# A change to a kernel

A Trainium2 kernel in Tile for eight cores. Each change is traced through the code before it is run; then its result is given, and at the end why.

## The inputs

From the reference program:

~~~python
kernel_name = 'mk_seq_preln_d1_jaxref_r8_80a1b8'
~~~

The reference program's inputs, by name, type and shape, before any split over the cores:

~~~text
L0_attn_x: bfloat16 [8, 512, 128]
L0_attn_Wq: bfloat16 [128, 128]
L0_attn_bq: bfloat16 [128]
L0_attn_Wk: bfloat16 [128, 128]
L0_attn_bk: bfloat16 [128]
L0_attn_Wv: bfloat16 [128, 128]
L0_attn_bv: bfloat16 [128]
L0_attn_Wo: bfloat16 [128, 128]
L0_attn_bo: bfloat16 [128]
L0_ffn_Wr: bfloat16 [8, 128]
L0_ffn_br: bfloat16 [8]
L0_ffn_W1: bfloat16 [8, 512, 128]
L0_ffn_b1: bfloat16 [8, 512]
L0_ffn_W2: bfloat16 [8, 128, 512]
L0_ffn_b2: bfloat16 [8, 128]
L0_ffn_gamma: bfloat16 [128]
L0_ffn_beta: bfloat16 [128]
~~~

## The kernel

This version passes the check below. Lines that stand in the diff are not repeated here, as marked.

~~~python
import contextlib
import numpy as np
import concourse.bass as bass
import concourse.tile as tile
from concourse import mybir
F32 = mybir.dt.float32
BF = mybir.dt.bfloat16
I32 = mybir.dt.int32
U32 = mybir.dt.uint32
ALU = mybir.AluOpType
AF = mybir.ActivationFunctionType
AX = mybir.AxisListType
ET = mybir.EngineType
PSUM = bass.MemoryType.PSUM
# ... lines 15 to 21 stand in the diff
        "L0_attn_x": (m, None, None),
        "L0_ffn_W1": (m, None, None),
# ... lines 24 to 29 stand in the diff
    I = {k[3:]: v for k, v in ins.items()}
    x = I["attn_x"]
    V, G, A, T = nc.vector, nc.gpsimd, nc.scalar, nc.tensor
    tab = np.zeros((128, 280), np.float32)
    tab[:, 0:128] = np.eye(128)
    for p in range(128):
        tab[p, 128 + 8 * (p // 8):128 + 8 * (p // 8) + 8] = 1.0
        tab[p, 256 + p // 8] = 1.0
        tab[p, 272:280] = np.arange(8)
    tab_d = nc.inline_tensor(tab, name="tabd")
# ... lines 40 to 58 stand in the diff
        cst = cp.tile([128, 280], F32, name="cst")
# ... lines 60 to 66 stand in the diff
        W1s = cp.tile([128, 4, 128], BF, name="W1s")
        nc.sync.dma_start(out=W1s[:], in_=I["ffn_W1"][0].rearrange("(fi p) d -> p fi d", p=128))
        W2s = cp.tile([128, 512], BF, name="W2s")
        nc.sync.dma_start(out=W2s[:], in_=I["ffn_W2"][0])
        b1r = cp.tile([4, 128], BF, name="b1r")
        nc.sync.dma_start(out=b1r[:], in_=I["ffn_b1"][0].rearrange("(fi p) -> fi p", p=128))
        def bcast(name, ap, n):
            t = cp.tile([128, n], BF, name=name)
            nc.sync.dma_start(out=t[:], in_=ap.partition_broadcast(128))
            return t
        bvB = bcast("bvB", I["attn_bv"][:], 128)
        boB = bcast("boB", I["attn_bo"][:], 128)
        wr = cp.tile([8, 128], BF, name="wr")
        nc.sync.dma_start(out=wr[:], in_=I["ffn_Wr"][:, :])
        br = cp.tile([8, 1], BF, name="br")
        nc.sync.dma_start(out=br[:], in_=I["ffn_br"][:].rearrange("(p o) -> p o", o=1))
        b2p = cp.tile([128, 128], BF, name="b2p")
        G.memset(b2p[:], 0.0)
        nc.sync.dma_start(out=b2p[0:8, :], in_=I["ffn_b2"][:, :])
        gammaB = bcast("gammaB", I["ffn_gamma"][:], 128)
        betaB = bcast("betaB", I["ffn_beta"][:], 128)
# ... lines 88 to 95 stand in the diff
        G.memset(onesb[:], 1.0)
        Va = cp.tile([128, 4, 16, 9], BF, name="Va")
        G.memset(Va[:], 1.0)
        mhalf = cp.tile([128, 1], F32, name="mhalf")
        G.memset(mhalf[:], -0.5)
        econst = cp.tile([128, 1], F32, name="econst")
        G.memset(econst[:], float(np.e))
        xas, rbps = [], []
        for i in range(2):
            t = cp.tile([128, 128], F32, name=f"xa{i}")
            G.memset(t[:, 127:128], 1.0)
            xas.append(t)
            t = cp.tile([128, 128], BF, name=f"rbp{i}")
            G.memset(t[:], 0.0)
# ... lines 110 to 249 stand in the diff
                        nm = wk.tile([128, 1], F32, name="snm")
# ... lines 251 to 446 stand in the diff
~~~

## The check

Each version is built for the chip and then run in the instruction-level simulator with its race detector on. The run must end, and the outputs must be finite and agree with the reference within bounds. A version can fail by a data race, a semaphore race, a deadlock, NaN or inf, wrong values, a read of memory that it has not written, or a refusal by the build. The simulator fills memory that was never written with NaN and refuses most reads of bytes that still belong to an earlier tile. Tile gives a tile its slot at its first write; tiles of one tag take their slots in the order in which the code first writes them, while other ready work may be reordered; a deadlock over slots is found when the kernel is built. The race detector takes semaphore waits and drains, with what follows from them, as order. Queue order serves between TensorE's matmuls and transposes, except in the row-tile case below; on another engine it does not order a compute instruction's write after an earlier compute instruction's read, whatever the distance. It also counts as data races, when nothing orders them, two engines on one PSUM bank and 32-partition quadrant, reads included; two matmuls from different row tiles of one tiling mode into one bank and quadrant; and two Pool instructions in which different Q7 cores both read or both write the same 16 partitions, the cores being counted from each operand's start partition. A wait on an engine's compute instruction covers its earlier compute instructions. Most reads of SBUF or PSUM bytes last written under another tensor's name are refused, padding included.

## Change 1, to the kernel above

~~~diff
--- before.py
+++ after.py
@@ -15,7 +15,6 @@
 SCALE = float(1.0 / np.sqrt(8.0))
 EPS = 1e-5
 SAFE = 60.0
-NDV = 6
 def input_shard_spec():
     m = ("core_a", "core_b", "hbm")
     return {
@@ -24,6 +23,57 @@
         "L0_ffn_W2": (m, None, None),
         "L0_ffn_b1": (m, None),
     }
+class Plan:
+    def __init__(self, bufs, t0):
+        self.bufs, self.t0, self.tasks = bufs, t0, []
+    def add(self, eng, dur, fn, deps=(), prio=0, alloc=None):
+        engs = (eng,) if isinstance(eng, str) else eng
+        durs = (dur,) if isinstance(dur, (int, float)) else dur
+        t = dict(engs=engs, durs=durs, fn=fn, deps=list(deps), prio=prio, alloc=alloc, users=[], fin=None, eng=None, n=len(self.tasks))
+        self.tasks.append(t)
+        return t
+    @staticmethod
+    def lat(a, b):
+        if a == b:
+            return 0 if a == "PE" else 130
+        return 200 if a == "PE" else 180 if b == "PE" else 140
+    def run(self):
+        free = {e: self.t0 for e in ("PE", "ACT", "DVE", "POOL", "NET")}
+        held = {c: [] for c in self.bufs}
+        todo = list(self.tasks)
+        while todo:
+            best = None
+            for t in todo:
+                if any(d["fin"] is None for d in t["deps"]):
+                    continue
+                wait = list(t["deps"])
+                if t["alloc"]:
+                    h = held[t["alloc"]]
+                    if len(h) >= self.bufs[t["alloc"]]:
+                        users = h[-self.bufs[t["alloc"]]]["users"]
+                        if any(u["fin"] is None for u in users):
+                            continue
+                        wait += users
+                opt = None
+                for e, d in zip(t["engs"], t["durs"]):
+                    es = free if e == "ALL" else () if e == "NET" else (e,)
+                    s = max([self.t0] + [free[x] for x in es] + [w["fin"] + self.lat(w["eng"], e) for w in wait])
+                    if opt is None or s + d < opt[1]:
+                        opt = (s, s + d, e)
+                key = (opt[0], t["prio"], t["n"])
+                if best is None or key < best[0]:
+                    best = (key, t, opt)
+            assert best is not None, [t["n"] for t in todo]
+            _, t, (s, f, e) = best
+            t["fin"], t["eng"], t["start"] = f, e, s
+            for x in (list(free) if e == "ALL" else (e,)):
+                free[x] = f
+            if t["alloc"]:
+                held[t["alloc"]].append(t)
+            todo.remove(t)
+        self.end = max(free.values())
+        for t in sorted(self.tasks, key=lambda t: (t["start"], t["n"])):
+            t["fn"](t)
 def kernel(tc, ins, outs):
     nc = tc.nc
     out = outs[0]
@@ -40,19 +90,16 @@
     with contextlib.ExitStack() as st:
         cp = st.enter_context(tc.tile_pool(name="const", bufs=1))
         wk = st.enter_context(tc.tile_pool(name="work", bufs=2))
-        wk3 = st.enter_context(tc.tile_pool(name="work3", bufs=3))
-        wp = st.enter_context(tc.tile_pool(name="wprob", bufs=3))
-        scp = st.enter_context(tc.tile_pool(name="scp", bufs=2, space=PSUM))
-        hpp = st.enter_context(tc.tile_pool(name="hpp", bufs=1, space=PSUM))
+        wk3 = st.enter_context(tc.tile_pool(name="work3", bufs=4))
+        wp = st.enter_context(tc.tile_pool(name="wprob", bufs=8))
+        scp = st.enter_context(tc.tile_pool(name="scp", bufs=3, space=PSUM))
+        hpp = st.enter_context(tc.tile_pool(name="hpp", bufs=2, space=PSUM))
         mip = st.enter_context(tc.tile_pool(name="mip", bufs=1, space=PSUM))
         pvp = st.enter_context(tc.tile_pool(name="pvp", bufs=1, space=PSUM))
         yp = st.enter_context(tc.tile_pool(name="yp", bufs=1, space=PSUM))
-        def sct():
-            return scp.tile([128, 2, 512], F32, name="sc", tag="sc")
-        def hpt(name, shape=(128, 512), dt=F32):
-            return hpp.tile(list(shape), dt, name=name, tag="h")
-        def mit(name, shape=(128, 512), dt=F32):
-            return mip.tile(list(shape), dt, name=name, tag="m")
+        pools = {"s": scp, "h": hpp, "m": mip, "v": pvp, "y": yp}
+        def pt_(cls, name, shape=(128, 512), dt=F32):
+            return pools[cls].tile(list(shape), dt, name=name, tag=cls)
         A.preload_act_table_set("natural_log_exp_and_others")
         x_sb = cp.tile([128, 4, 128], BF, name="x_sb")
         nc.sync.dma_start(out=x_sb[:], in_=x[0].rearrange("(p c) d -> p c d", p=128))
@@ -60,7 +107,7 @@
         nc.scalar.dma_start(out=cst[:], in_=tab_d[:, :])
         wsm = cp.tile([128, 4, 128], BF, name="wsm")
         for i, n in enumerate(["Wq", "Wk", "Wv", "Wo"]):
-            (nc.sync if i < 2 else nc.scalar).dma_start(out=wsm[:, i, :], in_=I["attn_" + n][:, :])
+            (nc.sync if i == 0 else nc.scalar).dma_start(out=wsm[:, i, :], in_=I["attn_" + n][:, :])
         bqk = cp.tile([128, 2], BF, name="bqk")
         nc.sync.dma_start(out=bqk[:, 0:1], in_=I["attn_bq"][:].rearrange("(p o) -> p o", o=1))
         nc.sync.dma_start(out=bqk[:, 1:2], in_=I["attn_bk"][:].rearrange("(p o) -> p o", o=1))
@@ -88,8 +135,11 @@
         identf = cst[:, 0:128]
         hmask = cst[:, 256:272]
         iota8 = cst[:, 272:280]
-        Kz = cp.tile([128, 16, 512], BF, name="Kz")
-        V.memset(Kz[:, NDV:, :], 0.0)
+        warm = cp.tile([128, 512], BF, name="warm")
+        V.memset(warm[:], 0.0)
+        pd = pt_("y", "pd")
+        for _ in range(11):
+            T.matmul(pd[:], lhsT=warm[:, 0:128], rhs=warm[:], start=True, stop=True)
         epst = cp.tile([128, 1], F32, name="epst")
         G.memset(epst[:], EPS)
         onesb = cp.tile([128, 128], BF, name="onesb")
@@ -110,140 +160,73 @@
             rbps.append(t)
         aslow = cp.tile([128, 4, 16, 8], BF, name="aslow")
         G.memset(aslow[:], 0.0)
+        Kzs = [cp.tile([128, 512], BF, name=f"Kz{h}") for h in range(16)]
         ybufs = [cp.tile([128, 128], BF, name=f"yb{c}") for c in range(4)]
         everys = [cp.tile([128, 8, 128], BF, name=f"every{c}") for c in range(4)]
-        wown = cp.tile([128, 2, 512], BF, name="wown")
+        wown = [cp.tile([128, 512], BF, name=f"wown{i}") for i in range(2)]
         W1T = cp.tile([128, 8, 512], BF, name="W1T")
         W2T = cp.tile([128, 8, 512], BF, name="W2T")
         cc = st.enter_context(tc.collective(replica_groups=[list(range(8))], shared_outs=[W1T[:], W2T[:]] + [e[:] for e in everys], sems=6))
         def share(i, dst, src):
             cc.remote_dma_broadcast_einops(dst, src, remote_sem=cc.sems[i], repeat="R p f -> S p R f")
             cc.wait_inc(cc.sems[i], 16, acquire=[dst])
+        st1 = cp.tile([128, 4, 6], F32, name="st1")
+        mv1 = cp.tile([128, 4, 2], F32, name="mv1")
+        rs1 = cp.tile([128, 4], F32, name="rs1")
+        xn = cp.tile([128, 4, 128], BF, name="xn")
         identb = cp.tile([128, 128], BF, name="identb")
-        V.tensor_copy(out=identb[:], in_=identf)
-        pw = hpt("pw", (128, 4, 128), BF)
+        bqkf = cp.tile([128, 2], F32, name="bqkf")
+        WT = cp.tile([128, 4, 128], BF, name="WT")
+        xnT = cp.tile([128, 512], BF, name="xnT")
+        for a in range(2):
+            cs = slice(2 * a, 2 * a + 2)
+            for c in (2 * a, 2 * a + 1):
+                V.bn_stats(out=st1[:, c, :], in_=x_sb[:, c, :])
+            for c in (2 * a, 2 * a + 1):
+                V.bn_aggr(out=mv1[:, c, :], in_=st1[:, c, :])
+            A.activation(rs1[:, cs], mv1[:, cs, 1], AF.Ln, bias=epst[:])
+            A.activation(rs1[:, cs], rs1[:, cs], AF.Exp, scale=-0.5)
+            if a == 0:
+                V.tensor_copy(out=identb[:], in_=identf)
+                G.tensor_copy(out=bqkf[:], in_=bqk[:])
+        pw = pt_("h", "pw", (128, 4, 128), BF)
         for i in range(4):
             T.transpose(pw[:, i, :], wsm[:, i, :], identb[:])
-        WT = cp.tile([128, 4, 128], BF, name="WT")
         A.copy(WT[:], pw[:])
-        bqkf = cp.tile([128, 2], F32, name="bqkf")
-        G.tensor_copy(out=bqkf[:], in_=bqk[:])
-        st1 = cp.tile([128, 4, 6], F32, name="st1")
-        mv1 = cp.tile([128, 4, 2], F32, name="mv1")
-        for c in range(4):
-            V.bn_stats(out=st1[:, c, :], in_=x_sb[:, c, :])
-        for c in range(4):
-            V.bn_aggr(out=mv1[:, c, :], in_=st1[:, c, :])
-        rs1 = cp.tile([128, 4], F32, name="rs1")
-        A.activation(rs1[:], mv1[:, :, 1], AF.Ln, bias=epst[:])
-        A.activation(rs1[:], rs1[:], AF.Exp, scale=-0.5)
-        xn = cp.tile([128, 4, 128], BF, name="xn")
-        for c in range(4):
-            V.tensor_scalar(out=xn[:, c, :], in0=x_sb[:, c, :], scalar1=mv1[:, c, 0:1], scalar2=rs1[:, c:c + 1], op0=ALU.subtract, op1=ALU.mult)
-        px = mit("px", (128, 512), BF)
-        for c in range(4):
-            T.transpose(px[:, c * 128:(c + 1) * 128], xn[:, c, :], identb[:])
-        xnT = cp.tile([128, 512], BF, name="xnT")
-        V.tensor_copy(out=xnT[:], in_=px[:])
-        pk = yp.tile([128, 512], F32, name="pk", tag="y")
-        T.matmul(pk[:], lhsT=WT[:, 1, :], rhs=xnT[:], start=True, stop=True)
-        pq = pvp.tile([128, 512], F32, name="pq", tag="pv")
-        T.matmul(pq[:], lhsT=WT[:, 0, :], rhs=xnT[:], start=True, stop=True)
+        for a in range(2):
+            px = pt_("hm"[a], "px", (128, 256), BF)
+            for c in (2 * a, 2 * a + 1):
+                V.tensor_scalar(out=xn[:, c, :], in0=x_sb[:, c, :], scalar1=mv1[:, c, 0:1], scalar2=rs1[:, c:c + 1], op0=ALU.subtract, op1=ALU.mult)
+                T.transpose(px[:, 128 * (c % 2):128 * (c % 2) + 128], xn[:, c, :], identb[:])
+            V.tensor_copy(out=xnT[:, 256 * a:256 * a + 256], in_=px[:])
+        pk = pt_("s", "pk")
+        pq = pt_("s", "pq")
+        for a in range(2):
+            s = slice(256 * a, 256 * a + 256)
+            T.matmul(pk[:, s], lhsT=WT[:, 1, :], rhs=xnT[:, s], start=True, stop=True)
+            T.matmul(pq[:, s], lhsT=WT[:, 0, :], rhs=xnT[:, s], start=True, stop=True)
         KT = cp.tile([128, 512], BF, name="KT")
         A.activation(KT[:], pk[:], AF.Identity, bias=bqkf[:, 1:2])
         QT = cp.tile([128, 512], BF, name="QT")
         V.tensor_scalar(out=QT[:], in0=pq[:], scalar1=bqkf[:, 0:1], scalar2=None, op0=ALU.add)
-        for h in range(NDV):
-            V.tensor_scalar(out=Kz[:, h, :], in0=KT[:], scalar1=hmask[:, h:h + 1], scalar2=None, op0=ALU.mult)
-        for h in range(NDV, 16):
-            nc.sync.dma_start(out=Kz[8 * h:8 * h + 8, h, :], in_=KT[8 * h:8 * h + 8, :])
-        xb = cp.tile([128, 4, 128], F32, name="xb")
-        G.tensor_tensor(out=xb[:], in0=x_sb[:], in1=boB[:].unsqueeze(1).to_broadcast([128, 4, 128]), op=ALU.add)
         W1p = cp.tile([128, 4, 128], BF, name="W1p")
         WrT = cp.tile([128, 8], F32, name="WrT")
         blkb = cp.tile([128, 128], BF, name="blkb")
         qsq = cp.tile([128, 2, 512], BF, name="qsq")
         unsafe_i = cp.tile([128, 1], I32, name="unsafe_i")
-        def setup():
-            pvv = mit("pvv", (128, 4, 128))
-            for c in range(4):
-                T.matmul(pvv[:, c, :], lhsT=xnT[:, c * 128:(c + 1) * 128], rhs=WT[:, 2, :], start=True, stop=True)
-            V.tensor_tensor(out=Va[:, :, :, 0:8], in0=pvv[:].rearrange("p c (h e) -> p c h e", e=8),
-                            in1=bvB[:].rearrange("p (h e) -> p h e", e=8).unsqueeze(1).to_broadcast([128, 4, 16, 8]), op=ALU.add)
-            G.tensor_tensor(out=W1p[:, :, 0:127], in0=W1s[:, :, 0:127], in1=W1s[:, :, 127:128].to_broadcast([128, 4, 127]), op=ALU.subtract)
-            pb1 = hpt("pb1", (128, 4), BF)
-            T.transpose(pb1[:], b1r[:], identb[0:4, 0:4])
-            V.tensor_copy(out=W1p[:, :, 127], in_=pb1[:])
-            yield
-            p2 = mit("p2", (128, 4, 128), BF)
-            for i in range(4):
-                T.transpose(p2[:, i, :], W2s[:, 128 * i:128 * i + 128], identb[:])
-            V.tensor_copy(out=wown[:, 1, :], in_=p2[:].rearrange("p i f -> p (i f)"))
-            share(1, W2T[:], wown[:, 1, :])
-            yield
-            p1 = hpt("p1", (128, 4, 128), BF)
-            for i in range(4):
-                T.transpose(p1[:, i, :], W1p[:, i, :], identb[:])
-            V.tensor_copy(out=wown[:, 0, :], in_=p1[:].rearrange("p i f -> p (i f)"))
-            share(0, W1T[:], wown[:, 0, :])
-            yield
-            G.tensor_copy(out=blkb[:], in_=cst[:, 128:256])
-            G.tensor_tensor(out=qsq[:, 0, :], in0=QT[:], in1=QT[:], op=ALU.mult)
-            G.tensor_tensor(out=qsq[:, 1, :], in0=KT[:], in1=KT[:], op=ALU.mult)
-            wrp = cp.tile([8, 128], F32, name="wrp")
-            wrf = cp.tile([8, 128], F32, name="wrf")
-            G.tensor_copy(out=wrf[:], in_=wr[:])
-            G.tensor_scalar(out=wrp[:, 0:127], in0=wrf[:, 0:127], scalar1=wrf[:, 127:128], scalar2=None, op0=ALU.subtract)
-            G.tensor_copy(out=wrp[:, 127:128], in_=br[:])
-            yield
-            yield
-            yield
-            yield
-            nmx = cp.tile([128, 2], F32, name="nmx")
-            for i in range(2):
-                pn = mit("pn")
-                T.matmul(pn[:], lhsT=blkb[:], rhs=qsq[:, i, :], start=True, stop=True)
-                V.reduce_max(out=nmx[:, i:i + 1], in_=pn[:], axis=AX.X)
-                yield
-            sfl = cp.tile([128, 1], BF, name="sfl")
-            V.tensor_tensor(out=nmx[:, 0:1], in0=nmx[:, 0:1], in1=nmx[:, 1:2], op=ALU.mult)
-            V.tensor_scalar(out=sfl[:], in0=nmx[:, 0:1], scalar1=(SAFE / SCALE) ** 2, scalar2=None, op0=ALU.is_le)
-            yield
-            pf = mit("pf")
-            T.matmul(pf[:, 0:1], lhsT=onesb[:], rhs=sfl[:], start=True, stop=True)
-            V.tensor_scalar(out=unsafe_i[:], in0=pf[:, 0:1], scalar1=127.5, scalar2=None, op0=ALU.is_lt)
-            pwr = hpt("pwr", (128, 8))
-            T.transpose(pwr[:], wrp[:], identf[0:8, 0:8])
-            V.tensor_copy(out=WrT[:], in_=pwr[:])
-        S = {}
-        def score(u):
-            c, p = divmod(u, 8)
-            t = sct()
-            for i in range(2):
-                for kt in range(4):
-                    T.matmul(t[:, i, kt * 128:(kt + 1) * 128], lhsT=Kz[:, 2 * p + i, kt * 128:(kt + 1) * 128], rhs=QT[:, c * 128:(c + 1) * 128], start=True, stop=True)
-            S[u] = t
-        def expo(u):
-            P = wp.tile([128, 2, 512], BF, name="P")
-            A.activation(P[:], S[u][:], AF.Exp, scale=SCALE)
-            S[u] = P
-        PV = {}
-        def pvmm(u):
-            c, p = divmod(u, 8)
-            P = S.pop(u)
-            if p == 0:
-                PV[c] = pvp.tile([128, 16, 9], F32, name="pv", tag="pv")
-            for i in range(2):
-                for kt in range(4):
-                    T.matmul(PV[c][:, 2 * p + i, :], lhsT=P[:, i, kt * 128:(kt + 1) * 128], rhs=Va[:, kt, 2 * p + i, :], start=(kt == 0), stop=(kt == 3))
-        def slow():
+        xb = cp.tile([128, 4, 128], F32, name="xb")
+        nmx = cp.tile([128, 2], F32, name="nmx")
+        wrp = cp.tile([8, 128], F32, name="wrp")
+        wrf = cp.tile([8, 128], F32, name="wrf")
+        sfl = cp.tile([128, 1], BF, name="sfl")
+        def slow(_):
             fl = nc.values_load(unsafe_i[0:1, 0:1], min_val=0, max_val=1, skip_runtime_bounds_check_because="0/1 flag")
             with tc.If(fl != 0):
                 with tc.For_i(0, 16, 1) as h:
                     Ks = wk.tile([128, 512], BF, name="sKz")
                     V.tensor_scalar(out=Ks[:], in0=KT[:], scalar1=hmask[:, bass.ds(h, 1)], scalar2=None, op0=ALU.mult)
                     for c in range(4):
-                        s = hpt("ss")
+                        s = pt_("h", "ss")
                         T.matmul(s[:], lhsT=QT[:, c * 128:(c + 1) * 128], rhs=Ks[:], start=True, stop=True)
                         m = wk.tile([128, 1], F32, name="sm")
                         V.reduce_max(out=m[:], in_=s[:], axis=AX.X)
@@ -251,196 +234,235 @@
                         V.tensor_scalar(out=nm[:], in0=m[:], scalar1=-SCALE, scalar2=None, op0=ALU.mult)
                         Ps = wk.tile([128, 512], BF, name="sP")
                         A.activation(Ps[:], s[:], AF.Exp, scale=SCALE, bias=nm[:])
-                        pt = mit("spt", (128, 4, 128), BF)
+                        pt = pt_("m", "spt", (128, 4, 128), BF)
                         for kt in range(4):
                             T.transpose(pt[:, kt, :], Ps[:, kt * 128:(kt + 1) * 128], identb[:])
                         PT = wk.tile([128, 4, 128], BF, name="sPT")
                         V.tensor_copy(out=PT[:], in_=pt[:])
-                        o = mit("so", (128, 9))
+                        o = pt_("m", "so", (128, 9))
                         for kt in range(4):
                             T.matmul(o[:], lhsT=PT[:, kt, :], rhs=Va[:, kt, bass.ds(h, 1), :].rearrange("p o k -> p (o k)"), start=(kt == 0), stop=(kt == 3))
                         r = wk.tile([128, 1], F32, name="sr")
                         V.reciprocal(r[:], o[:, 8:9])
                         V.tensor_scalar(out=aslow[:, c, bass.ds(h, 1), :].rearrange("p o k -> p (o k)"), in0=o[:, 0:8], scalar1=r[:], scalar2=None, op0=ALU.mult)
-        def rsqrt(o, var, on_act):
-            t = wk.tile([128, 1], F32, name="rst")
-            if on_act:
-                A.activation(t[:], var, AF.Ln, bias=epst[:])
-                A.activation(o, t[:], AF.Exp, scale=-0.5)
+        plan = Plan({"s": 3, "h": 2, "m": 1, "v": 1, "y": 1, "P": 8, "hs": 4}, 0)
+        add = plan.add
+        downs = []
+        EITHER, RELU, WCP = ("DVE", "ACT"), (600, 480), (335, 480)
+        H = {}
+        def ps(key, cls, *a, **k):
+            H[key] = pt_(cls, key[0] if isinstance(key, tuple) else key, *a, **k)
+            return H[key]
+        masks = []
+        for h in range(16):
+            masks.append(add("DVE", 265, lambda _, h=h: V.tensor_scalar(out=Kzs[h][:], in0=KT[:], scalar1=hmask[:, h:h + 1], scalar2=None, op0=ALU.mult), prio=-1 + h * 0.4))
+        def f_pvv(_):
+            pvv = ps("pvv", "m", (128, 4, 128))
+            for c in range(4):
+                T.matmul(pvv[:, c, :], lhsT=xnT[:, c * 128:(c + 1) * 128], rhs=WT[:, 2, :], start=True, stop=True)
+        def f_va(_):
+            V.tensor_tensor(out=Va[:, :, :, 0:8], in0=H["pvv"][:].rearrange("p c (h e) -> p c h e", e=8),
+                            in1=bvB[:].rearrange("p (h e) -> p h e", e=8).unsqueeze(1).to_broadcast([128, 4, 16, 8]), op=ALU.add)
+        t_pvv = add("PE", 264, f_pvv, prio=1, alloc="m")
+        t_va = add("DVE", 602, f_va, [t_pvv], prio=0.5)
+        t_pvv["users"] = [t_va]
+        def f_w1p(_):
+            G.tensor_tensor(out=W1p[:, :, 0:127], in0=W1s[:, :, 0:127], in1=W1s[:, :, 127:128].to_broadcast([128, 4, 127]), op=ALU.subtract)
+        def f_pb1(_):
+            pb1 = ps("pb1", "h", (128, 4), BF)
+            T.transpose(pb1[:], b1r[:], identb[0:4, 0:4])
+        def f_tr(i):
+            def f(_):
+                p = ps("pt%d" % i, "h", (128, 4, 128), BF)
+                for j in range(4):
+                    T.transpose(p[:, j, :], W1p[:, j, :] if i == 0 else W2s[:, 128 * j:128 * j + 128], identb[:])
+            return f
+        def cpy(t, out, in_):
+            if t["eng"] == "DVE":
+                V.tensor_copy(out=out, in_=in_)
             else:
-                V.tensor_scalar(out=t[:], in0=var, scalar1=EPS, scalar2=None, op0=ALU.add)
-                G.tensor_tensor(out=o, in0=t[:], in1=mhalf[:], op=ALU.pow)
-        D = {}
-        ready = []
-        def post(c, last):
-            pv = PV.pop(c)
-            rec = wk.tile([128, 16], F32, name="rec")
-            V.reciprocal(rec[:], pv[:, :, 8])
-            at = wk.tile([128, 16, 8], BF, name="at")
-            V.tensor_tensor(out=at[:], in0=pv[:, :, 0:8], in1=rec[:].unsqueeze(2).to_broadcast([128, 16, 8]), op=ALU.mult)
-            atf = at[:].rearrange("p h e -> p (h e)")
-            V.copy_predicated(atf, unsafe_i[:].to_broadcast([128, 128]), aslow[:, c].rearrange("p h e -> p (h e)"))
-            yield
-            pt = mit("pt", (128, 128), BF)
-            T.transpose(pt[:], atf, identb[:])
-            aT = wk.tile([128, 128], BF, name="aT")
-            V.tensor_copy(out=aT[:], in_=pt[:])
-            yield
-            po = mit("po", (128, 128))
-            T.matmul(po[:], lhsT=aT[:], rhs=WT[:, 3, :], start=True, stop=True)
-            x1 = wk.tile([128, 128], F32, name="x1")
-            V.tensor_tensor(out=x1[:], in0=po[:], in1=xb[:, c, :], op=ALU.add)
-            s6 = wk.tile([128, 6], F32, name="s6")
-            V.bn_stats(out=s6[:], in_=x1[:])
-            mv = wk.tile([128, 2], F32, name="mv")
-            V.bn_aggr(out=mv[:], in_=s6[:])
-            rs = wk.tile([128, 1], F32, name="rs")
-            rsqrt(rs[:], mv[:, 1:2], last)
-            if not last:
-                yield
-                yield
+                A.copy(out, in_)
+        t_w1p = add("POOL", 1105, f_w1p, prio=1)
+        t_xb = add("POOL", 990, lambda _: G.tensor_tensor(out=xb[:], in0=x_sb[:], in1=boB[:].unsqueeze(1).to_broadcast([128, 4, 128]), op=ALU.add), prio=9)
+        t_pb1 = add("PE", 13, f_pb1, prio=2, alloc="h")
+        t_pb1c = add("DVE", 70, lambda _: V.tensor_copy(out=W1p[:, :, 127], in_=H["pb1"][:]), [t_pb1], prio=2)
+        t_pb1["users"] = [t_pb1c]
+        for i in (1, 0):
+            t = add("PE", 264, f_tr(i), [t_w1p, t_pb1c] if i == 0 else [], prio=2, alloc="h")
+            t2 = add(EITHER, WCP, lambda t, i=i: cpy(t, wown[i][:], H["pt%d" % i][:].rearrange("p i f -> p (i f)")), [t], prio=2)
+            t["users"] = [t2]
+            t_sh = add("POOL", 150, lambda _, i=i: share(i, (W1T if i == 0 else W2T)[:], wown[i][:]), [t2], prio=0)
+            H["sh", i] = add("NET", 5500, lambda _: None, [t_sh])
+        t_bk = add("POOL", 230, lambda _: G.tensor_copy(out=blkb[:], in_=cst[:, 128:256]), prio=3)
+        rm = []
+        for i in range(2):
+            t_q = add("POOL", 1107, lambda _, i=i: G.tensor_tensor(out=qsq[:, i, :], in0=(QT, KT)[i][:], in1=(QT, KT)[i][:], op=ALU.mult), prio=3)
+            t_pn = add("PE", 264, lambda _, i=i: T.matmul(ps(("pn", i), "m")[:], lhsT=blkb[:], rhs=qsq[:, i, :], start=True, stop=True), [t_bk, t_q], prio=3, alloc="m")
+            t_rm = add("DVE", 600, lambda _, i=i: V.reduce_max(out=nmx[:, i:i + 1], in_=H["pn", i][:], axis=AX.X), [t_pn], prio=3)
+            t_pn["users"] = [t_rm]
+            rm.append(t_rm)
+        t = add("DVE", 70, lambda _: V.tensor_tensor(out=nmx[:, 0:1], in0=nmx[:, 0:1], in1=nmx[:, 1:2], op=ALU.mult), rm, prio=3)
+        t = add("DVE", 70, lambda _: V.tensor_scalar(out=sfl[:], in0=nmx[:, 0:1], scalar1=(SAFE / SCALE) ** 2, scalar2=None, op0=ALU.is_le), [t], prio=3)
+        t_pf = add("PE", 13, lambda _: T.matmul(ps("pf", "m")[:, 0:1], lhsT=onesb[:], rhs=sfl[:], start=True, stop=True), [t], prio=3, alloc="m")
+        t_uns = add("DVE", 66, lambda _: V.tensor_scalar(out=unsafe_i[:], in0=H["pf"][:, 0:1], scalar1=127.5, scalar2=None, op0=ALU.is_lt), [t_pf], prio=3)
+        t_pf["users"] = [t_uns]
+        def f_wr(_):
+            G.tensor_copy(out=wrf[:], in_=wr[:])
+            G.tensor_scalar(out=wrp[:, 0:127], in0=wrf[:, 0:127], scalar1=wrf[:, 127:128], scalar2=None, op0=ALU.subtract)
+            G.tensor_copy(out=wrp[:, 127:128], in_=br[:])
+        t_wr = add("POOL", 1200, f_wr, prio=4)
+        t_pwr = add("PE", 13, lambda _: T.transpose(ps("pwr", "m", (128, 8))[:], wrp[:], identf[0:8, 0:8]), [t_wr], prio=4, alloc="m")
+        t_wrT = add("DVE", 73, lambda _: V.tensor_copy(out=WrT[:], in_=H["pwr"][:]), [t_pwr], prio=4)
+        t_pwr["users"] = [t_wrT]
+        def f_score(c, h):
+            def f(_):
+                s = ps(("sc", c, h), "s", (128, 4, 128))
+                for kt in range(4):
+                    T.matmul(s[:, kt, :], lhsT=Kzs[h][:, kt * 128:(kt + 1) * 128], rhs=QT[:, c * 128:(c + 1) * 128], start=True, stop=True)
+            return f
+        def f_exp(c, h):
+            def f(_):
+                P = H["P", c, h] = wp.tile([128, 4, 128], BF, name="P")
+                A.activation(P[:], H["sc", c, h][:], AF.Exp, scale=SCALE)
+            return f
+        def f_pv(c, h):
+            def f(_):
+                if h == 0:
+                    ps(("pv", c), "v", (128, 16, 9))
+                for kt in range(4):
+                    T.matmul(H["pv", c][:, h, :], lhsT=H["P", c, h][:, kt, :], rhs=Va[:, kt, h, :], start=(kt == 0), stop=(kt == 3))
+            return f
+        def chain(c, last):
+            N = {}
+            p0 = 1 + c * 0.01
+            def tile_(n, shape, dt=F32, pool=wk):
+                N[n] = pool.tile(list(shape), dt, name=n)
+                return N[n]
+            def dve(dur, fn, deps, prio=p0):
+                return add("DVE", dur, lambda _: fn(), deps, prio)
+            pvt = H["t_pv", c]
+            t_rec = dve(165, lambda: V.reciprocal(tile_("rec", (128, 16))[:], H["pv", c][:, :, 8]), [pvt])
+            t_at = dve(202, lambda: V.tensor_tensor(out=tile_("at", (128, 16, 8), BF)[:], in0=H["pv", c][:, :, 0:8], in1=N["rec"][:].unsqueeze(2).to_broadcast([128, 16, 8]), op=ALU.mult), [t_rec])
+            H["t_pv0", c]["users"] = [t_rec, t_at]
+            t_cp = dve(202, lambda: V.copy_predicated(N["at"][:].rearrange("p h e -> p (h e)"), unsafe_i[:].to_broadcast([128, 128]), aslow[:, c].rearrange("p h e -> p (h e)")), [t_at, H["slow"]])
+            def pe(dur, fn, deps, cls="m", prio=p0):
+                return add("PE", dur, lambda _: fn(), deps, prio, alloc=cls)
+            t_pt = pe(66, lambda: T.transpose(ps(("pt", c), "m", (128, 128), BF)[:], N["at"][:].rearrange("p h e -> p (h e)"), identb[:]), [t_cp])
+            t_aT = dve(131, lambda: V.tensor_copy(out=tile_("aT", (128, 128), BF)[:], in_=H["pt", c][:]), [t_pt])
+            t_pt["users"] = [t_aT]
+            t_po = pe(66, lambda: T.matmul(ps(("po", c), "m", (128, 128))[:], lhsT=N["aT"][:], rhs=WT[:, 3, :], start=True, stop=True), [t_aT])
+            t_x1 = dve(202, lambda: V.tensor_tensor(out=tile_("x1", (128, 128))[:], in0=H["po", c][:], in1=xb[:, c, :], op=ALU.add), [t_po, t_xb])
+            t_po["users"] = [t_x1]
+            def ln(xname, pre, dep):
+                t = dve(202, lambda: V.bn_stats(out=tile_(pre + "s6", (128, 6))[:], in_=N[xname][:]), [dep])
+                t_mv = dve(75, lambda: V.bn_aggr(out=tile_(pre + "mv", (128, 2))[:], in_=N[pre + "s6"][:]), [t])
+                if last:
+                    t = add("ACT", 188, lambda _: A.activation(tile_(pre + "rt", (128, 1))[:], N[pre + "mv"][:, 1:2], AF.Ln, bias=epst[:]), [t_mv], -1)
+                    t = add("ACT", 94, lambda _: A.activation(tile_(pre + "rs", (128, 1))[:], N[pre + "rt"][:], AF.Exp, scale=-0.5), [t], -1)
+                else:
+                    t = dve(69, lambda: V.tensor_scalar(out=tile_(pre + "rt", (128, 1))[:], in0=N[pre + "mv"][:, 1:2], scalar1=EPS, scalar2=None, op0=ALU.add), [t_mv])
+                    t = add("POOL", 505, lambda _: G.tensor_tensor(out=tile_(pre + "rs", (128, 1))[:], in0=N[pre + "rt"][:], in1=mhalf[:], op=ALU.pow), [t], 0)
+                return t_mv, t
+            _, t_rs = ln("x1", "a", t_x1)
             xa = xas[c % 2]
-            V.tensor_scalar(out=xa[:, 0:127], in0=x1[:, 0:127], scalar1=mv[:, 0:1], scalar2=rs[:], op0=ALU.subtract, op1=ALU.mult)
-            xn2 = wk.tile([128, 128], F32, name="xn2")
-            G.tensor_scalar(out=xn2[:], in0=x1[:], scalar1=mv[:, 0:1], scalar2=rs[:], op0=ALU.subtract, op1=ALU.mult)
-            x1b = wk.tile([128, 128], F32, name="x1b")
-            G.tensor_tensor(out=x1b[:], in0=x1[:], in1=betaB[:], op=ALU.add)
-            yield
-            pxa = mit("pxa", (128, 128))
-            T.transpose(pxa[:], xa[:], identf)
-            xaT = wk.tile([128, 128], F32, name="xaT")
-            V.tensor_copy(out=xaT[:], in_=pxa[:])
-            xaTb = wk.tile([128, 128], BF, name="xaTb")
-            (A.copy if last else G.tensor_copy)(xaTb[:], xaT[:])
-            yield
-            pl = mit("pl", (128, 8))
-            T.matmul(pl[:], lhsT=xaT[:], rhs=WrT[:], start=True, stop=True)
-            lg = wk.tile([128, 8], F32, name="lg")
-            V.tensor_copy(out=lg[:], in_=pl[:])
-            mx = wk.tile([128, 8], F32, name="mx")
-            V.max(out=mx[:], in_=lg[:])
-            nd = wk.tile([128, 1], F32, name="nd")
-            V.tensor_tensor(out=nd[:], in0=mx[:, 1:2], in1=mx[:, 0:1], op=ALU.subtract)
-            w = wk.tile([128, 2], F32, name="w")
-            ex = wk.tile([128, 1], F32, name="ex")
+            t_xa = dve(256, lambda: V.tensor_scalar(out=xa[:, 0:127], in0=N["x1"][:, 0:127], scalar1=N["amv"][:, 0:1], scalar2=N["ars"][:], op0=ALU.subtract, op1=ALU.mult), [t_rs])
+            t_xn2 = add("POOL", 763, lambda _: G.tensor_scalar(out=tile_("xn2", (128, 128))[:], in0=N["x1"][:], scalar1=N["amv"][:, 0:1], scalar2=N["ars"][:], op0=ALU.subtract, op1=ALU.mult), [t_rs], 3)
+            t_x1b = add("POOL", 381, lambda _: G.tensor_tensor(out=tile_("x1b", (128, 128))[:], in0=N["x1"][:], in1=betaB[:], op=ALU.add), [t_x1], 4)
+            t_pxa = pe(130, lambda: T.transpose(ps(("pxa", c), "m", (128, 128))[:], xa[:], identf), [t_xa])
+            t_xaT = dve(198, lambda: V.tensor_copy(out=tile_("xaT", (128, 128))[:], in_=H["pxa", c][:]), [t_pxa])
+            t_xaTb = add("ACT" if last else "POOL", 200 if last else 230, lambda t: (A.copy if last else G.tensor_copy)(tile_("xaTb", (128, 128), BF)[:], N["xaT"][:]), [t_xaT], 0)
+            t_pxa["users"] = [t_xaT]
+            t_pl = pe(30, lambda: T.matmul(ps(("pl", c), "m", (128, 8))[:], lhsT=N["xaT"][:], rhs=WrT[:], start=True, stop=True), [t_xaT, t_wrT])
+            t_lg = dve(73, lambda: V.tensor_copy(out=tile_("lg", (128, 8))[:], in_=H["pl", c][:]), [t_pl])
+            t_pl["users"] = [t_lg]
+            t_mx = dve(77, lambda: V.max(out=tile_("mx", (128, 8))[:], in_=N["lg"][:]), [t_lg])
+            t_nd = dve(69, lambda: V.tensor_tensor(out=tile_("nd", (128, 1))[:], in0=N["mx"][:, 1:2], in1=N["mx"][:, 0:1], op=ALU.subtract), [t_mx])
             if last:
-                A.activation(ex[:], nd[:], AF.Exp)
+                t_ex = add("ACT", 94, lambda _: A.activation(tile_("ex", (128, 1))[:], N["nd"][:], AF.Exp), [t_nd], -1)
             else:
-                G.tensor_tensor(out=ex[:], in0=econst[:], in1=nd[:], op=ALU.pow)
-            ix = wk.tile([128, 8], U32, name="ix")
-            V.max_index(out=ix[:], in_max=mx[:], in_values=lg[:])
-            ixf = wk.tile([128, 2], F32, name="ixf")
-            V.tensor_copy(out=ixf[:], in_=ix[:, 0:2])
-            if not last:
-                yield
-                yield
-            e1 = wk.tile([128, 1], F32, name="e1")
-            V.tensor_scalar(out=e1[:], in0=ex[:], scalar1=1.0, scalar2=None, op0=ALU.add)
-            V.reciprocal(w[:, 0:1], e1[:])
-            V.tensor_tensor(out=w[:, 1:2], in0=w[:, 0:1], in1=ex[:], op=ALU.mult)
-            r0 = wk.tile([128, 8], F32, name="r0")
-            V.tensor_scalar(out=r0[:], in0=iota8, scalar1=ixf[:, 0:1], scalar2=w[:, 0:1], op0=ALU.is_equal, op1=ALU.mult)
-            r1 = wk.tile([128, 8], F32, name="r1")
-            V.tensor_scalar(out=r1[:], in0=iota8, scalar1=ixf[:, 1:2], scalar2=w[:, 1:2], op0=ALU.is_equal, op1=ALU.mult)
+                t_ex = add("POOL", 505, lambda _: G.tensor_tensor(out=tile_("ex", (128, 1))[:], in0=econst[:], in1=N["nd"][:], op=ALU.pow), [t_nd], 0)
+            t_ix = dve(77, lambda: V.max_index(out=tile_("ix", (128, 8), U32)[:], in_max=N["mx"][:], in_values=N["lg"][:]), [t_mx])
+            t_ixf = dve(70, lambda: V.tensor_copy(out=tile_("ixf", (128, 2))[:], in_=N["ix"][:, 0:2]), [t_ix])
+            t_e1 = dve(69, lambda: V.tensor_scalar(out=tile_("e1", (128, 1))[:], in0=N["ex"][:], scalar1=1.0, scalar2=None, op0=ALU.add), [t_ex])
+            t_w0 = dve(75, lambda: V.reciprocal(tile_("w0", (128, 1))[:], N["e1"][:]), [t_e1])
+            t_w1 = dve(69, lambda: V.tensor_tensor(out=tile_("w1", (128, 1))[:], in0=N["w0"][:], in1=N["ex"][:], op=ALU.mult), [t_w0])
+            t_r0 = dve(194, lambda: V.tensor_scalar(out=tile_("r0", (128, 8))[:], in0=iota8, scalar1=N["ixf"][:, 0:1], scalar2=N["w0"][:], op0=ALU.is_equal, op1=ALU.mult), [t_ixf, t_w0])
+            t_r1 = dve(194, lambda: V.tensor_scalar(out=tile_("r1", (128, 8))[:], in0=iota8, scalar1=N["ixf"][:, 1:2], scalar2=N["w1"][:], op0=ALU.is_equal, op1=ALU.mult), [t_ixf, t_w1])
             rbp = rbps[c % 2]
-            V.tensor_tensor(out=rbp[:, 0:8], in0=r0[:], in1=r1[:], op=ALU.add)
-            yield
-            xr = wk.tile([128, 8, 128], BF, name="xr")
-            for g in range(2):
-                pr = mit("pr", (128, 4, 128))
+            t_rb = dve(77, lambda: V.tensor_tensor(out=rbp[:, 0:8], in0=N["r0"][:], in1=N["r1"][:], op=ALU.add), [t_r0, t_r1])
+            def f_pr(g):
+                if g == 0:
+                    N["xr"] = [wk.tile([128, 4, 128], BF, name=f"xr{i}") for i in range(2)]
+                pr = ps(("pr", c, g), "m", (128, 4, 128))
                 for i in range(4):
                     e = 4 * g + i
                     T.matmul(pr[:, i, :], lhsT=rbp[:, e:e + 1].to_broadcast([128, 128]), rhs=identb[:], start=True, stop=True)
-                V.tensor_tensor(out=xr[:, 4 * g:4 * g + 4, :], in0=pr[:], in1=xaTb[:].unsqueeze(1).to_broadcast([128, 4, 128]), op=ALU.mult)
-                yield
-            D[c] = (xr, xn2, x1b, rbp)
-            ready.append(ffn(c, last))
-        tail = [False]
-        def ffn(c, last):
-            xr, xn2, x1b, rbp = D[c]
-            hs = {}
-            Y = yp.tile([128, 128], F32, name="Y", tag="y")
-            rT = wk.tile([128, 128], BF, name="rT")
-            def down(e):
-                h = hs.pop(e)
-                for i in range(4):
-                    T.matmul(Y[:], lhsT=h[:, i, :], rhs=W2T[:, e, 128 * i:128 * i + 128], start=(e == 0 and i == 0), stop=False, skip_group_check=True)
+            t_xr = []
+            for g in range(2):
+                t_pr = pe(270, lambda g=g: f_pr(g), [t_rb])
+                t = dve(602, lambda g=g: V.tensor_tensor(out=N["xr"][g][:], in0=H["pr", c, g][:], in1=N["xaTb"][:].unsqueeze(1).to_broadcast([128, 4, 128]), op=ALU.mult), [t_pr, t_xaTb])
+                t_pr["users"] = [t]
+                t_xr.append(t)
+            q0 = 4 + c * 0.1
+            t_prt = pe(66, lambda: T.transpose(ps(("prt", c), "m", (128, 128), BF)[:], rbp[:], identb[:]), [t_rb], prio=q0)
+            t_rT = dve(131, lambda: V.tensor_copy(out=tile_("rT", (128, 128), BF)[:], in_=H["prt", c][:]), [t_prt], prio=q0)
+            t_prt["users"] = [t_rT]
+            def f_b2():
+                ps(("Y", c), "y", (128, 128))
+                T.matmul(H["Y", c][:], lhsT=N["rT"][:], rhs=b2p[:], start=True, stop=False, skip_group_check=True)
+            t_b2 = pe(66, f_b2, [t_rT], "y", q0)
+            prev = t_b2
             for e in range(8):
-                if tail[0]:
-                    hp = sct()[:, e % 2, :]
-                else:
-                    hp = hpt("hp")[:]
-                for i in range(4):
-                    T.matmul(hp[:, 128 * i:128 * i + 128], lhsT=W1T[:, e, 128 * i:128 * i + 128], rhs=xr[:, e, :], start=True, stop=True)
-                hs[e] = wk3.tile([128, 4, 128], BF, name="hs")
-                if e % 2 == 1 if tail[0] else e % 4 == 3:
-                    A.activation(hs[e][:].rearrange("p i t -> p (i t)"), hp, AF.Relu)
-                else:
-                    V.tensor_scalar(out=hs[e][:].rearrange("p i t -> p (i t)"), in0=hp, scalar1=0.0, scalar2=None, op0=ALU.max)
-                yield
-                if e > 0:
-                    down(e - 1)
-                if e == 1:
-                    prt = mit("prt", (128, 128), BF)
-                    T.transpose(prt[:], rbp[:], identb[:])
-                    V.tensor_copy(out=rT[:], in_=prt[:])
-                yield
-            T.matmul(Y[:], lhsT=rT[:], rhs=b2p[:], start=False, stop=False, skip_group_check=True)
-            down(7)
-            yield
-            z = wk.tile([128, 128], F32, name="z")
-            V.tensor_tensor(out=z[:], in0=Y[:], in1=xn2[:], op=ALU.add)
-            s6 = wk.tile([128, 6], F32, name="s6b")
-            V.bn_stats(out=s6[:], in_=z[:])
-            mv = wk.tile([128, 2], F32, name="mvb")
-            V.bn_aggr(out=mv[:], in_=s6[:])
-            rs = wk.tile([128, 1], F32, name="rsb")
-            rsqrt(rs[:], mv[:, 1:2], last)
-            zc = wk.tile([128, 128], F32, name="zc")
-            V.scalar_tensor_tensor(out=zc[:], in0=z[:], scalar=mv[:, 0:1], in1=gammaB[:], op0=ALU.subtract, op1=ALU.mult)
-            if not last:
-                yield
-                yield
-            V.scalar_tensor_tensor(out=ybufs[c][:], in0=zc[:], scalar=rs[:], in1=x1b[:], op0=ALU.mult, op1=ALU.add)
-            share(2 + c, everys[c][:], ybufs[c][:])
-            nc.sync.dma_start(out=out[:, :, :].rearrange("b (p c) d -> c p b d", p=128)[c], in_=everys[c][:])
-        gens = {"setup": None, "post": None, "ffn": None}
-        def step(k):
-            if k == "ffn" and gens[k] is None and ready:
-                gens[k] = ready.pop(0)
-            g = gens[k]
-            if g is None:
-                return
-            try:
-                next(g)
-            except StopIteration:
-                gens[k] = None
-        NU = 32
-        gens["setup"] = setup()
-        with tc.manual_schedule(engines={ET.PE, ET.DVE, ET.Activation}):
-            score(0)
-            for s in range(NU + 1):
-                if s + 1 < NU:
-                    score(s + 1)
-                if s < NU:
-                    expo(s)
-                step("setup")
-                step("post")
-                step("ffn")
-                if s > 0:
-                    pvmm(s - 1)
-                    if s % 8 == 0:
-                        while gens["setup"]:
-                            step("setup")
-                        if s == 8:
-                            slow()
-                        while gens["post"]:
-                            step("post")
-                        gens["post"] = post(s // 8 - 1, s == NU)
-                step("setup")
-                step("post")
-                step("ffn")
-            tail[0] = True
-            while any(gens.values()) or ready:
-                step("post")
-                step("ffn")
+                cls = "s" if e in H["tail", c] else "h"
+                def f_up(e=e, cls=cls):
+                    hp = ps(("hp", c, e), cls, (128, 4, 128))
+                    for i in range(4):
+                        T.matmul(hp[:, i, :], lhsT=W1T[:, e, 128 * i:128 * i + 128], rhs=N["xr"][e // 4][:, e % 4, :], start=True, stop=True)
+                def f_relu(t, e=e):
+                    hs = wk3.tile([128, 4, 128], BF, name="hs")
+                    N["hs", e] = hs
+                    if t["eng"] == "DVE":
+                        V.tensor_scalar(out=hs[:], in0=H["hp", c, e][:], scalar1=0.0, scalar2=None, op0=ALU.max)
+                    else:
+                        A.activation(hs[:], H["hp", c, e][:], AF.Relu)
+                def f_down(e=e):
+                    for i in range(4):
+                        T.matmul(H["Y", c][:], lhsT=N["hs", e][:, i, :], rhs=W2T[:, e, 128 * i:128 * i + 128], start=False, stop=(e == 7 and i == 3), skip_group_check=True)
+                back = [downs[-4]] if len(downs) >= 4 else []
+                t_up = pe(270, f_up, [t_xr[e // 4], H["sh", 0]] + back + H["s_done"] * (cls == "s"), cls, q0 + 0.01 * e + 0.005)
+                t_re = add(EITHER, RELU, f_relu, [t_up], 2 + q0 + 0.01 * e, alloc="hs")
+                t_up["users"] = [t_re]
+                t_dn = add("PE", 270, lambda _, f=f_down: f(), [t_re, prev, H["sh", 1]], q0 + 0.01 * e)
+                t_re["users"] = [t_dn]
+                downs.append(t_dn)
+                prev = t_dn
+            t_z = dve(202, lambda: V.tensor_tensor(out=tile_("z", (128, 128))[:], in0=H["Y", c][:], in1=N["xn2"][:], op=ALU.add), [prev, t_xn2])
+            t_b2["users"] = [t_z]
+            t_mv, t_rs = ln("z", "b", t_z)
+            t_zc = dve(263, lambda: V.scalar_tensor_tensor(out=tile_("zc", (128, 128))[:], in0=N["z"][:], scalar=N["bmv"][:, 0:1], in1=gammaB[:], op0=ALU.subtract, op1=ALU.mult), [t_mv])
+            t_y = dve(263, lambda: V.scalar_tensor_tensor(out=ybufs[c][:], in0=N["zc"][:], scalar=N["brs"][:], in1=N["x1b"][:], op0=ALU.mult, op1=ALU.add), [t_zc, t_rs, t_x1b])
+            def f_out(_):
+                share(2 + c, everys[c][:], ybufs[c][:])
+                nc.sync.dma_start(out=out[:, :, :].rearrange("b (p c) d -> c p b d", p=128)[c], in_=everys[c][:])
+            add("POOL", 150, f_out, [t_y], 0)
+        H["s_done"] = []
+        H["tail", 0], H["tail", 1], H["tail", 2], H["tail", 3] = (), (), (1, 3, 4, 6), (1, 3, 4, 6)
+        for c in range(4):
+            prev_pv = None
+            for h in range(16):
+                u = 16 * c + h
+                t_s = add("PE", 270, f_score(c, h), [masks[h]], prio=-3 + u * 0.001, alloc="s")
+                t_e = add("ACT", 480, f_exp(c, h), [t_s], prio=-2, alloc="P")
+                t_s["users"] = [t_e]
+                t_v = add("PE", 102, f_pv(c, h), [t_e, t_va] + ([prev_pv] if prev_pv else []), prio=0.5, alloc="v" if h == 0 else None)
+                t_e["users"] = [t_v]
+                if h == 0:
+                    H["t_pv0", c] = t_v
+                prev_pv = t_v
+            H["t_pv", c] = prev_pv
+            H["s_done"] = [t_e]
+        H["slow"] = add("ALL", 1000, slow, [t_uns, H["t_pv", 0]], prio=0)
+        for c in range(4):
+            chain(c, c == 3)
+        with tc.manual_schedule(engines={ET.PE, ET.DVE, ET.Activation, ET.Pool}):
+            plan.run()
~~~

### Trace

1. Hunks in the diff's order.
 - `NDV` goes. `Plan` arrives, a greedy list scheduler that calls each task's `fn` in order of computed start.
 - Pools: `wk3` 4, `wp` 8, `scp` 3 one-bank tiles, `hpp` 2. `pt_` replaces the tile helpers. `Wk` loads on the scalar queue.
 - `Kz` becomes sixteen `Kzs`. `warm` and `pd` feed 11 matmuls. `wown` splits in two.
 - Layernorm, transposes and q/k run in halves, with `pk` and `pq` on tag "s".
 - The generators become plan tasks: masks, V, weight shares, the flag, `slow` on "ALL", `chain(c)`, and score/exp/pv for 64 units.
 - `manual_schedule` now includes Pool.

2. PSUM. `scp` has 3 one-bank slots, `hpp` 2, and `mip`, `pvp` and `yp` one each: 8 banks, which the Trainium skill's PSUM page gives as the total. Every tile is at most 2 KiB per partition ([128,16,9] fp32 is 576 bytes). This fits.

3. New operands. `warm` is memset before its matmuls, and `pd` is written and never read. Every `Kzs[h]` is written over all 512 columns by its mask task, on which the c = 0 scores depend; later c read the same bytes. `xnT` halves are written before the matmuls on `s`. `Va` takes columns 0 to 7 from `f_va`, and column 8 keeps the memset 1.0. GpSimd operands such as `qsq`, `W1p` and `xb` are all in SBUF. No unwritten read appears here.

4. Accumulation in `pv`: each head's kt = 0 has `start=True` on its own 9 columns and finishes four matmuls before the next head starts, ordered by `prev_pv`. The PSUM page says a first matmul clears bits, not data, so finished heads keep their sums. In `Y`, `f_b2` starts and the downs follow through `prev`. Both hold.

5. Slots the plan models: s 3, h 2, m 1, v 1, y 1, P 8, hs 4. These equal the pools' `bufs`. A task with `alloc` waits for the users of the tile `bufs` earlier, so for these classes the emitted order puts users first. The `wk` pool (bufs=2) is not in the plan: `rec`, `at`, `aT`, `x1` and the rest carry no `alloc`. The question is whether emitted order ever writes a third tile of one `wk` tag before the first one's last reader.

6. The candidate is `at`. `t_at` depends on `t_rec` only, hence on pv of its c. Its readers `t_cp` (`[t_at, H["slow"]]`) and `t_pt` come after `slow`. If `slow` is emitted after `t_at` of c = 2, the third `at` needs the slot of the first, whose readers are later. So when does `run` pick `slow`?

7. `slow` has engine "ALL": `es = free`, so its start is at least the maximum of all `free` values, ACT's included, and prio is 0. An exp task has prio -2 and start max(free[ACT], score fin + 200, P users). With key `(opt[0], t["prio"], t["n"])`, an exp able to start at free[ACT] never loses: equal start, lower prio.

8. Is a ready exp always there? Let exp k-1 finish at T. Score k reuses the slot of exp k-3, which finished at T - 960. It may start at T - 960 + 180 = T - 780 and end at T - 510, so exp k may start at T - 310, before T. One non-preempted PE task of at most 270 ahead of it moves this to T - 40, still before T. Scores win ties at prio -3. PE load per unit is 270 + 102 = 372 against ACT's 480, so no backlog grows.

9. The other limit is P with 8 slots: exp k waits for pv k-8. At the turn of c, pv(1,0) waits for `t_rec` and `t_at` of c = 0. Let E be the end of exp 15. pv(0,15) ends at E + 302, rec starts at E + 502, at starts at E + 797 and ends at E + 999, and pv(1,0) starts at E + 1179 and ends at E + 1281. Exp 24, which needs that slot, is due at E + 3840. A 600 ns DVE task in the way does not change this. No gap on ACT opens at the turns of c.

10. Is `slow` ready early enough to run before this? It needs `t_uns` and pv(0,15), so it becomes a candidate about 16 × 480 ns in. Masks (16 × 265 on DVE) are finished by then. From there, at each pick either exp k is ready at free[ACT], or a score or pv has an earlier start. `slow` is therefore passed over through exps 16 to 63, until the exps run out. Nothing else breaks the run: the FFN relus that could occupy ACT all depend on `slow` through `t_cp`.

11. Emitted order meanwhile. `t_rec` and `t_at` for c = 0 come after exp 15, for c = 1 after exp 31, and for c = 2 after exp 47, because v's single slot is released by them and no dependence on `slow` holds them. So DVE's order is at(0), at(1), at(2), …, then the instructions of `slow`, then `t_cp(0)`. This is also the order of first writes to tag "at".

12. Slots: at(0) takes slot 0 and at(1) slot 1. at(2) waits for slot 0's release, which needs `copy_predicated` of c = 0 on DVE and its transpose on PE. Both stand after at(2) in emission, and `manual_schedule` fixes DVE and PE order. DVE cannot pass at(2) to reach `t_cp(0)`. Could another tag rescue it? `wk` gives "at" only two slots, and the default tag is the name. The cycle closes.

13. Check on `rec`: rec(2) reuses rec(0), read by at(0) earlier in DVE order, so that tag is sound. Inside `slow`, the m and h tags need earlier tiles' users emitted first; by then the setup tasks have long since run, so nothing is held there.

14. Remaining places. Shares use semaphores 0 to 5 once each. `hs` ties between ACT and DVE only swap slots, with downs in order. Neither outranks step 12.

15. Weighing: the cycle over "at" follows from the fixed plan order rather than from timing in the run, so it is met when slots are assigned at build, before any race or value could show. The uncertainty is the hand-computed schedule, whose margin in step 8 is 40 ns at worst. The forecast is a deadlock over slots.

Verdict before the run: it deadlocks (chance of passing: 10 in 100).

### Result

The version deadlocked.

~~~text
concourse.bass_interp.DeadlockException: Deadlock detected!
Tile at_912 (needed by I-913, InstTensorTensor from kernel.py::345) is waiting for a slot of tag 'at' (without tag= or offset=, a tile's tag is its name) of pool 'work' (bufs=2); all of that tag's slots are held by at_550, at_731.
Tile pv_919 (needed by I-920, InstMatmult from kernel.py::333) is waiting for a slot of tag 'v' of pool 'pvp' (bufs=1); all of that tag's slots are held by pv_738.
If the tiles on a line above must be live at the same time, raise bufs= for their tag or give some of them another tag.
Core 0, ins I-921, InstMatmult from kernel.py::333 deadlocked waiting for instruction I-920, InstMatmult from kernel.py::333 to start in instruction I-921
Core 0, ins I-922, InstMatmult from kernel.py::333 deadlocked waiting for instruction I-921, InstMatmult from kernel.py::333 to start in instruction I-922
Core 0, ins I-929, InstMatmult from kernel.py::333 deadlocked waiting for instruction I-928, InstMatmult from kernels/tile_own_e
~~~

## Trying a fix

Step 12 found it: at_912 is at(2), at_550 and at_731 are at(0) and at(1), and pv_919 waits for pv_738, which at_912 reads. The excerpt is cut. All four chains need own `wk` slots; `xas` and `rbps`, reused by `c % 2`, carry the same slip.

~~~diff
--- before.py
+++ after.py
@@ -90,5 +90,5 @@
     with contextlib.ExitStack() as st:
         cp = st.enter_context(tc.tile_pool(name="const", bufs=1))
-        wk = st.enter_context(tc.tile_pool(name="work", bufs=2))
+        wk = st.enter_context(tc.tile_pool(name="work", bufs=4))
         wk3 = st.enter_context(tc.tile_pool(name="work3", bufs=4))
         wp = st.enter_context(tc.tile_pool(name="wprob", bufs=8))
@@ -152,5 +152,5 @@
         G.memset(econst[:], float(np.e))
         xas, rbps = [], []
-        for i in range(2):
+        for i in range(4):
             t = cp.tile([128, 128], F32, name=f"xa{i}")
             G.memset(t[:, 127:128], 1.0)
@@ -365,5 +365,5 @@
                 return t_mv, t
             _, t_rs = ln("x1", "a", t_x1)
-            xa = xas[c % 2]
+            xa = xas[c]
             t_xa = dve(256, lambda: V.tensor_scalar(out=xa[:, 0:127], in0=N["x1"][:, 0:127], scalar1=N["amv"][:, 0:1], scalar2=N["ars"][:], op0=ALU.subtract, op1=ALU.mult), [t_rs])
             t_xn2 = add("POOL", 763, lambda _: G.tensor_scalar(out=tile_("xn2", (128, 128))[:], in0=N["x1"][:], scalar1=N["amv"][:, 0:1], scalar2=N["ars"][:], op0=ALU.subtract, op1=ALU.mult), [t_rs], 3)
@@ -389,5 +389,5 @@
             t_r0 = dve(194, lambda: V.tensor_scalar(out=tile_("r0", (128, 8))[:], in0=iota8, scalar1=N["ixf"][:, 0:1], scalar2=N["w0"][:], op0=ALU.is_equal, op1=ALU.mult), [t_ixf, t_w0])
             t_r1 = dve(194, lambda: V.tensor_scalar(out=tile_("r1", (128, 8))[:], in0=iota8, scalar1=N["ixf"][:, 1:2], scalar2=N["w1"][:], op0=ALU.is_equal, op1=ALU.mult), [t_ixf, t_w1])
-            rbp = rbps[c % 2]
+            rbp = rbps[c]
             t_rb = dve(77, lambda: V.tensor_tensor(out=rbp[:, 0:8], in0=N["r0"][:], in1=N["r1"][:], op=ALU.add), [t_r0, t_r1])
             def f_pr(g):
~~~

Each chain writes each `wk` tag once, so four slots leave no reuse between chains, including late-read `xn2`, `x1b` and `xr`. Four `xas` and `rbps` keep a later chain from overwriting an operand before its read. The computed plan is unchanged. The `wk` tiles grow by under 24 KiB per partition, which should fit. The remaining risk is a hidden PSUM slot cycle or race after `slow`; the planned classes make it moderate. Chance of passing: 77 in 100.

The patched version passed the check.

The run confirms that no slot deadlock, race or wrong value is left for the check; the patched version was not run on a chip. The patch cures the fault and gives up SBUF space, no part of the change. "All four chains need own `wk` slots" is not proven: three were not tried. `xas` and `rbps` are likewise reused without the plan knowing it, but they are `cp` tiles written in place and wait for no slot: a later chain's write emitted before an earlier chain's read would give wrong values, not this deadlock. No run tested those hunks alone. `slow` keeps `prio=0`.

## Why change 1 failed

The rule, printed in the message, is that a pool tag has `bufs` slots and a tile waits until one is released. `Plan` models only its `alloc` classes, so nothing in it waits for a `wk` slot.

In the kernel before, `slow()` was emitted at `s == 8`, before the first `post`, and each `post` ran out before the next began.

On a chip. The build stops while the instructions are being ordered, so no program exists and nothing reaches a chip.

The trace in hindsight. The forecast before the run was right, and by the right cause. Steps 6, 7, 11 and 12 decided it.

Step 9 is false: "pv(0,15) ends at E + 302" uses 200 for ACT to PE, where `lat` gives 180, so the earliest end is E + 282. Its later times move too: `rec` starts at E + 482, `at` at E + 777 and ends at E + 979, and pv(1,0) runs from E + 1159 to E + 1261. All stay far below E + 3840, so the conclusion holds.

The result settles that a user of at(0) comes after at(2). The tile numbers rise by 181 from each `at` to the next, which 16 units of 11 and five for the `pv` tile, `rec` and `at` fill, so neither `slow` nor `t_cp` stands between them. That `slow` is passed over through exp 63 is not settled by any run; the pass of the patched version does not show where `slow` stands.

To carry over. When a planner fixes engine order but models only some pools' slots, check each tag it does not model: count the tiles written before the first one's last reader, above all where that reader waits for a task needing every engine.
